# Interleaved row layout for the stacked keys and queries, with fewer stacking DMAs, zeroed query stacks and a shorter warm-up

A Trainium2 kernel in raw Bass, reviewed for correctness before it was run.

## The reference

~~~python
import numpy as np
import jax
import jax.numpy as jnp
def _softmax(x, axis=-1):
    return jax.nn.softmax(x, axis=axis)
def _gelu(x):
    return jax.nn.gelu(x, approximate=True)
def _silu(x):
    return jax.nn.silu(x)
def _sigmoid(x):
    return jax.nn.sigmoid(x)
def _layernorm(x, axis=-1, eps=1e-05):
    m = jnp.mean(x, axis=axis, keepdims=True)
    v = jnp.var(x, axis=axis, keepdims=True)
    return (x - m) / jnp.sqrt(v + eps)
def _scatter_add(tgt, idx, src, axis=0):
    return tgt.at[idx].add(src)
def _segment_sum(src, seg, n):
    return jax.ops.segment_sum(src, seg, n)
kernel_name = 'mk_xattn_ffn_d1_seqx_r8_356559'
def setup_inputs(seed: int=0):
    np.random.seed(seed)
    _w = jnp.asarray
    def _rec_inputs():
        import jax
        import jax.numpy as jnp
        _rk = jax.random.key(seed)
        x = -0.000125 + 0.9999 * jax.random.normal(jax.random.fold_in(_rk, 1), (4, 256, 256), jnp.float32)
        _lenS = 256 - jax.random.randint(jax.random.fold_in(_rk, 7), (4,), 0, max(1, 256 // 4) + 1, jnp.int32)
        _lenS2 = 256 - jax.random.randint(jax.random.fold_in(_rk, 8), (4,), 0, max(1, 256 // 4) + 1, jnp.int32)
        _ctx_2048P = jax.random.normal(jax.random.fold_in(_rk, 11), (4, 16, 256), jnp.float32)
        _ctx_2048c = jax.random.dirichlet(jax.random.fold_in(_rk, 511), 0.3 * jnp.ones((16,), jnp.float32), (4, 256))
        _ctx_2048t = jnp.einsum('bsk,bkd->bsd', _ctx_2048c, _ctx_2048P)
        _ctx_2048t = _ctx_2048t * jax.lax.rsqrt(jnp.mean(jnp.square(_ctx_2048t)) + 1e-12) * 0.953939
        ctx_2048 = 4.13588e-05 + 0.999923 * (_ctx_2048t + 0.3 * jax.random.normal(jax.random.fold_in(_rk, 611), (4, 256, 256), jnp.float32))
        return (x, ctx_2048)
    x, ctx_2048 = _rec_inputs()
    def _L0_xattn_setup():
        import jax, jax.numpy as jnp
        import numpy as np
        D_MODEL = 256
        NUM_HEADS = 16
        HEAD_DIM = D_MODEL // NUM_HEADS
        key = jax.random.key(seed)
        ks = jax.random.split(key, 10)
        B, S, T = (4, 512, 128)
        s = 1.0 / np.sqrt(D_MODEL)
        inp = {'query': jax.random.normal(ks[0], (B, S, D_MODEL), jnp.float32), 'key_value': jax.random.normal(ks[1], (B, T, D_MODEL), jnp.float32), 'Wq': jax.random.normal(ks[2], (D_MODEL, D_MODEL), jnp.float32) * s, 'bq': jnp.zeros((D_MODEL,), jnp.float32), 'Wk': jax.random.normal(ks[3], (D_MODEL, D_MODEL), jnp.float32) * s, 'bk': jnp.zeros((D_MODEL,), jnp.float32), 'Wv': jax.random.normal(ks[4], (D_MODEL, D_MODEL), jnp.float32) * s, 'bv': jnp.zeros((D_MODEL,), jnp.float32), 'Wo': jax.random.normal(ks[5], (D_MODEL, D_MODEL), jnp.float32) * s, 'bo': jnp.zeros((D_MODEL,), jnp.float32)}
        return inp
    _L0_xattn_all = _L0_xattn_setup()
    _L0_xattn_in = {k: v for k, v in _L0_xattn_all.items() if k in ('Wq', 'bq', 'Wk', 'bk', 'Wv', 'bv', 'Wo', 'bo')}
    del _L0_xattn_all
    def _L0_ffn_setup():
        import jax, jax.numpy as jnp
        import numpy as np
        B, S, H = (4, 256, 256)
        E = 8
        F = H // E
        TOPK = 2
        LORA_R = 16
        LORA_SCALE = 1.0
        key = jax.random.key(seed)
        ks = jax.random.split(key, 7)
        x = jax.random.normal(ks[0], (B, S, H), dtype=jnp.float32)
        G = jax.random.normal(ks[1], (H, E), dtype=jnp.float32)
        gate_w = jax.random.normal(ks[2], (E, F, H), dtype=jnp.float32) * np.float32(np.sqrt(2.0 / H))
        up_w = jax.random.normal(ks[3], (E, F, H), dtype=jnp.float32) * np.float32(np.sqrt(2.0 / H))
        down_w = jax.random.normal(ks[4], (E, H, F), dtype=jnp.float32) * np.float32(np.sqrt(2.0 / F))
        lora_A = jax.random.normal(ks[5], (E, LORA_R, H), dtype=jnp.float32) * np.float32(np.sqrt(2.0 / H))
        lora_B = jax.random.normal(ks[6], (E, H, LORA_R), dtype=jnp.float32) * np.float32(np.sqrt(2.0 / LORA_R))
        return {'x': x, 'G': G, 'gate_w': gate_w, 'up_w': up_w, 'down_w': down_w, 'lora_A': lora_A, 'lora_B': lora_B}
    _L0_ffn_all = _L0_ffn_setup()
    _L0_ffn_in = {k: v for k, v in _L0_ffn_all.items() if k in ('G', 'gate_w', 'up_w', 'down_w', 'lora_A', 'lora_B')}
    del _L0_ffn_all
    return {'x': x, 'ctx_2048': ctx_2048, 'L0_xattn_Wq': _L0_xattn_in['Wq'], 'L0_xattn_bq': _L0_xattn_in['bq'], 'L0_xattn_Wk': _L0_xattn_in['Wk'], 'L0_xattn_bk': _L0_xattn_in['bk'], 'L0_xattn_Wv': _L0_xattn_in['Wv'], 'L0_xattn_bv': _L0_xattn_in['bv'], 'L0_xattn_Wo': _L0_xattn_in['Wo'], 'L0_xattn_bo': _L0_xattn_in['bo'], 'L0_ffn_G': _L0_ffn_in['G'], 'L0_ffn_gate_w': _L0_ffn_in['gate_w'], 'L0_ffn_up_w': _L0_ffn_in['up_w'], 'L0_ffn_down_w': _L0_ffn_in['down_w'], 'L0_ffn_lora_A': _L0_ffn_in['lora_A'], 'L0_ffn_lora_B': _L0_ffn_in['lora_B']}
def reference(x, ctx_2048, L0_xattn_Wq, L0_xattn_bq, L0_xattn_Wk, L0_xattn_bk, L0_xattn_Wv, L0_xattn_bv, L0_xattn_Wo, L0_xattn_bo, L0_ffn_G, L0_ffn_gate_w, L0_ffn_up_w, L0_ffn_down_w, L0_ffn_lora_A, L0_ffn_lora_B):
    import jax
    import jax.numpy as jnp
    def _L0_xattn_ref(query, key_value, Wq, bq, Wk, bk, Wv, bv, Wo, bo):
        import jax, jax.numpy as jnp
        import numpy as np
        D_MODEL = 256
        NUM_HEADS = 16
        HEAD_DIM = D_MODEL // NUM_HEADS
        B, S, _ = query.shape
        T = key_value.shape[1]
        Q = query @ Wq.T + bq
        K = key_value @ Wk.T + bk
        V = key_value @ Wv.T + bv
        Q = Q.reshape(B, S, NUM_HEADS, HEAD_DIM).transpose(0, 2, 1, 3)
        K = K.reshape(B, T, NUM_HEADS, HEAD_DIM).transpose(0, 2, 1, 3)
        V = V.reshape(B, T, NUM_HEADS, HEAD_DIM).transpose(0, 2, 1, 3)
        scale = 1.0 / np.sqrt(HEAD_DIM).astype(np.float32)
        scores = jnp.einsum('bhsd,bhtd->bhst', Q, K) * scale
        attn = jax.nn.softmax(scores, axis=-1)
        ctx = jnp.einsum('bhst,bhtd->bhsd', attn, V)
        ctx = ctx.transpose(0, 2, 1, 3).reshape(B, S, D_MODEL)
        return ctx @ Wo.T + bo
    def _L0_ffn_ref(x, G, gate_w, up_w, down_w, lora_A, lora_B):
        import jax, jax.numpy as jnp
        import numpy as np
        B, S, H = (4, 256, 256)
        E = 8
        F = H // E
        TOPK = 2
        LORA_R = 16
        LORA_SCALE = 1.0
        scores = jax.nn.softmax(jnp.einsum('bsh,he->bse', x, G), axis=-1)
        value, indices = jax.lax.top_k(scores, TOPK)
        onehot = jax.nn.one_hot(indices, E, dtype=value.dtype)
        w = jnp.einsum('bsk,bske->bse', value, onehot)
        gate = jax.nn.silu(jnp.einsum('bsh,efh->bsef', x, gate_w))
        up = jnp.einsum('bsh,efh->bsef', x, up_w)
        gated = gate * up
        out = jnp.einsum('bsef,bse,ehf->bsh', gated, w, down_w)
        lr = jnp.einsum('bsh,erh->bser', x, lora_A)
        out = out + LORA_SCALE * jnp.einsum('bser,bse,ehr->bsh', lr, w, lora_B)
        return out
    x = x + _L0_xattn_ref(_layernorm(x, axis=-1), ctx_2048, L0_xattn_Wq, L0_xattn_bq, L0_xattn_Wk, L0_xattn_bk, L0_xattn_Wv, L0_xattn_bv, L0_xattn_Wo, L0_xattn_bo)
    x = x + _L0_ffn_ref(_layernorm(x, axis=-1), L0_ffn_G, L0_ffn_gate_w, L0_ffn_up_w, L0_ffn_down_w, L0_ffn_lora_A, L0_ffn_lora_B)
    return x
_drawn_inputs = setup_inputs
def setup_inputs(seed=0):
    import zlib
    import numpy as np
    out = dict(_drawn_inputs(seed))
    spreads = {'L0_xattn_bq': (0.0, 0.1),
     'L0_xattn_bk': (0.0, 0.1),
     'L0_xattn_bv': (0.0, 0.1),
     'L0_xattn_bo': (0.0, 0.1)}
    factors = {}
    for name, (base, spread) in spreads.items():
        noise = np.random.default_rng([zlib.crc32(name.encode()), seed]).standard_normal(out[name].shape)
        drawn = base * np.exp(spread * noise) if base else spread * noise
        out[name] = jnp.asarray(drawn.astype(out[name].dtype))
    for name, factor in factors.items():
        out[name] = (out[name] * factor).astype(out[name].dtype)
    return out
~~~

## The kernel before

This version passed the check below.

Parts that the change does not touch are left out, as marked.

~~~python
from contextlib import ExitStack
import concourse.bass as bass
from concourse import mybir
F32 = mybir.dt.float32
F32R = mybir.dt.float32r
ALU = mybir.AluOpType
ACT = mybir.ActivationFunctionType
AX = mybir.AxisListType
P = 128
B, S, T, D = 4, 256, 256, 256
HEADS = 16
HD = D // HEADS
PAIRS = HEADS // 2
E, F, R = 8, 32, 16
EF, ER = E * F, E * R
KT = D // P
ST = S // P
TT = T // P
QUAD = 32
GROUPS = HEADS // 4
BLK = S // QUAD
EPS = 1e-5
SCALE = HD ** -0.5
NSTACK = 3
NBANK = 8
NWARM = 24
NPAIR = 4
HALF = P // 2
ROWS = 3 * HD
WHOLE = {("k", 0), ("q", 0), ("v", 0)}
ON_POOL = {("x2T", 0), ("x2T", 1), ("x2T", 2), ("weigh", 0), ("weigh", 1), ("weigh", 2),
           ("ctx", 1), ("ctx", 2), ("ctx", 3), ("k", 2), ("k", 3), ("q", 2), ("q", 3)}
ON_ACT = {("norm1", 1), ("norm1", 2), ("norm1", 3), ("norm2", 0), ("norm2", 1), ("norm2", 2)}
ORDERS = {
    "tensor": """
        k:0@0 v:0@1 xT:0@2 q:0@0 xT:1@1 k:1@2 v:1@3 v:2@0 q:1@1 v:3@0 max:0.0@2 max:0.1@4 max:0.2@6 bias:0@1
        xT:2@2 k:2@3 max:0.3@4 k:3@1 max:0.4@2 max:0.5@6 max:0.6@4 max:0.7@2 q:2@6 xT:3@7 max:1.0@4 mrow:0@2
        max:1.1@2 max:1.2@4 q:3@1 max:1.3@2 max:1.4@6 attn:0.0@4 attn:0.1@2 max:1.5@4 attn:0.2@6 u:0.0@1
        max:1.6@2 attn:0.3@4 max:1.7@6 attn:0.4@2 u:0.1@1 mrow:1@4 attn:0.5@6 attn:0.6@2 attn:0.7@4 max:2.0@6
        u:1.0@1 max:2.1@2 max:2.2@6 attn:1.0@4 u:1.1@1 max:2.3@2 attn:1.1@4 max:2.4@6 attn:1.2@4 max:2.5@2
        u:2.0@0 max:2.6@6 attn:1.3@4 max:2.7@2 attn:1.4@4 attn:1.5@6 u:2.1@0 mrow:2@2 attn:1.6@4 max:3.0@6
        u:3.0@1 max:3.1@2 max:3.2@4 attn:1.7@6 attn:2.0@2 attn:2.1@6 u:3.1@1 attn:2.2@4 attn:2.3@2 o:0@0
        attn:2.4@4 attn:2.5@6 attn:2.6@2 u:4.0@1 u:4.1@1 o:1@0 attn:2.7@4 x2T:0@1 max:3.3@6 max:3.4@2 u:5.0@0
        max:3.5@4 max:3.6@6 u:5.1@0 max:3.7@2 glu1:0@1 glu0:0@4 x2T:1@5 mrow:3@2 low:0@3 o:2@0 attn:3.0@2
# ... lines 45 to 49 left out
    "scalar": """
        biases c:0 obias wk wv k:0 wq xT:0 norm1:1 v:0 q:0 qhi:0 k:1 v:1 xT:1 qlo:0 v:2 q:1 norm1:2 xT:2 k:2
        wf norm1:3 k:3 xT:3 mrow:0 q:2 q:3 attn:0.0-4 mrow:1 attn:0.5-7 attn:1.0 v:3 attn:1.1-5 mrow:2
        attn:1.6-7 attn:2.0-5 norm2:0 attn:2.6-7 x2T:0 norm2:1 glu0:0 glu1:0 mrow:3 x2T:1 low:0 exps:0
        attn:3.0-1 glu0:1 attn:3.2-3 norm2:2 low:1 exps:1 attn:3.4-6 glu1:1 lT:0 attn:3.7 hT:0 x2T:2 low:2
        hT:1 exps:2 lT:1 glu0:2 glu1:2 x2T:3 low:3 lT:2 exps:3 glu0:3 hT:2 glu1:3 lT:3 hT:3
    """,
    "vector": """
        minus:0 ln1:0 wk ln1:1 norm1:0 k:0 wv wq q:0 ln1:2 xT:1 k:1 q:1 max:0.0-1 bias:0 xT:2 max:0.2-3 ln1:3
        max:0.4-7 max:1.0 xT:3 max:1.1-7 u:0 max:2.0-7 u:1 max:3.0-2 u:2 u:3 o:0 ln2:0 u:4 o:1 ln2:1
        max:3.3-7 u:5 glu0:0 glu1:0 route1:0 route2:0 o:2 ln2:2 route3:0 glu0:1 route1:1 route2:1 route3:1
        u:6 glu1:1 u:7 down:0 o:3 ln2:3 route1:2 route2:2 norm2:3 glu0:2 route3:2 glu1:2 x2T:3 down:1
        route1:3 route2:3 route3:3 glu0:3 glu1:3 weigh:3 down:2 down:3
    """,
    "gpsimd": """
        ones minus:1 minus:2 ln1:0 ln1:1 ctx:1 consts ctx:2 ctx:3 ln1:2 xo:0 xo:1 k:2 ln1:3 wf k:3 q:2 q:3
        ln2:0 xo:2 xo:3 x2T:0 ln2:1 x2T:1 ln2:2 weigh:0 weigh:1 x2T:2 ln2:3 weigh:2
    """,
    "sync": """
        x:0 wk x:1 wv c:1 wq khi:0 c:2 c:3 x:2 klo:0 outs khi:1 qhi:1 x:3 wf klo:1 qlo:1 khi:2 mstack:0 klo:2
        qhi:2 qlo:2 mstack:1 qhi:3 khi:3 qlo:3 klo:3 mstack:2 mstack:3 out:0 out:1 out:2 out:3
    """,
}
def plan(engine):
    stages = []
    for word in ORDERS[engine].split():
        word, _, bank = word.partition("@")
        name, _, at = word.partition(":")
        item, _, steps = at.partition(".")
        first, _, last = (steps or "0").partition("-")
        stages += [(name, int(item or 0), i, bank) for i in range(int(first), int(last or first) + 1)]
    return stages
def xattn_moe_kernel(nc, x, ctxT, wattn, wffn, woT, wdown, loraB, biases, bo, out):
    WORK, PAIR, BEFORE, used, last = {}, {}, {}, [0] * NBANK, [None] * NBANK
    for name, b, i, at in plan("tensor"):
        bank = int(at)
        if name in ("max", "attn"):
            me, mine = (name, PAIRS * b + i), (bank, bank + 1)
            PAIR[me] = bank
        else:
            me, mine = (name, b), (bank,)
            if me in WORK:
# ... lines 92 to 97 left out
    WEIGHTS = {name: (n, slice(n * D, (n + 1) * D)) for n, name in enumerate(("wk", "wq", "wv"))}
    def turn_of(order, name):
        return [b for n, b, _, _ in order if n == name]
    HI_TURN = {name: n + 1 for n, name in enumerate(n for n, _, _, _ in plan("scalar") if n in WEIGHTS)}
    LO_TURN = {name: n + 1 for n, name in enumerate(n for n, _, _, _ in plan("vector") if n in WEIGHTS)}
    with ExitStack() as ctx:
        def sb(name, shape, dt=F32):
            return ctx.enter_context(nc.sbuf_tensor(name, shape, dt))
        def sem(name):
            return ctx.enter_context(nc.semaphore(name))
        unit = [ctx.enter_context(nc.psum_tensor(f"unit{i}", [P, 2, 2, S], F32)) for i in range(NBANK // 2)]
        work = [unit[i // 2][:, i % 2] for i in range(NBANK)]
        WA, WF = 3 * D, 2 * EF + ER + E
        wa_hi, wa_lo = sb("wa_hi", [P, KT, WA], F32R), sb("wa_lo", [P, KT, WA], F32R)
        wf_hi, wf_lo = sb("wf_hi", [P, KT, WF], F32R), sb("wf_lo", [P, KT, WF], F32R)
        wo = sb("wo", [P, KT, D])
        wd = sb("wd", [P, EF // P, D])
        lb = sb("lb", [P, D])
        bias_sb, bo_sb = sb("bias_sb", [P, 3 * KT]), sb("bo_sb", [P, D])
        bq_sb, bk_sb, bv_sb = (bias_sb[:, n * KT:(n + 1) * KT] for n in range(3))
        ident = sb("ident", [P, P])
        earlier = sb("earlier", [P, E, E])
        mhalf = sb("mhalf", [P, ST])
        xs = sb("xs", [P, B, ST, D])
        xo = sb("xo", [P, 2, ST, D])
        cT = sb("cT", [P, 2, KT, T])
        cT_hi, cT_lo = sb("cT_hi", [P, 2, KT, T], F32R), sb("cT_lo", [P, 2, KT, T], F32R)
        stats = sb("stats", [P, 2, B, ST, 6])
        mv = sb("mv", [P, 2, B, ST, 2])
# ... lines 127 to 129 left out
        xn = sb("xn", [P, 2, ST, D])
        xT_hi, xT_lo = sb("xT_hi", [P, 2, KT, S], F32R), sb("xT_lo", [P, 2, KT, S], F32R)
        k_hi, k_lo = sb("k_hi", [P, 2, KT, T], F32R), sb("k_lo", [P, 2, KT, T], F32R)
        q_hi, q_lo = sb("q_hi", [P, 2, KT, S], F32R), sb("q_lo", [P, 2, KT, S], F32R)
        vaug = sb("vaug", [P, 3, TT, HEADS, QUAD])
        kstack = [sb(f"kstack{i}", [P, PAIRS, T], F32R) for i in range(NSTACK)]
        qstack = [sb(f"qstack{i}", [P, PAIRS, S], F32R) for i in range(NSTACK)]
        rowmax = sb("rowmax", [P, 2, ST, 2, PAIRS])
        mT = sb("mT", [HEADS, 2, S], F32R)
        probs = sb("probs", [P, NPAIR, 2, TT, S])
        flat_probs = probs[:].rearrange("p n j t s -> p (n j t s)")
        wa = flat_probs[:, 0:KT * WA].rearrange("p (k o) -> p k o", k=KT)
        wf = flat_probs[:, KT * WA:KT * (WA + WF)].rearrange("p (k o) -> p k o", k=KT)
        uT = sb("uT", [P, 2, BLK, QUAD])
        rden = sb("rden", [P, 2, BLK])
        un = sb("un", [P, 2, BLK, 2, HD])
        attnT = sb("attnT", [P, 2, 2, S])
        x2 = xs
# ... lines 148 to 152 left out
        esum, einv = sb("esum", [P, ST]), sb("einv", [P, ST])
        wexp = sb("wexp", [P, 2, ST, E])
        th = sb("th", [P, 2, ST, EF])
        hid = sb("hid", [P, 2, ST, EF])
        hidT = sb("hidT", [P, EF // P, S])
        lw = sb("lw", [P, 2, ST, ER])
        lT = sb("lT", [P, S])
        res = sb("res", [P, 2, ST, D])
        x_in = [sem(f"x_in{b}") for b in range(B)]
        c_in = [sem(f"c_in{b}") for b in range(B)]
        wk_in, wq_in, wv_in, wf_in = sem("wk_in"), sem("wq_in"), sem("wv_in"), sem("wf_in")
        bias_in, out_bias_in = sem("bias_in"), sem("out_bias_in")
        wo_in, wd_in = sem("wo_in"), sem("wd_in")
        consts, earlier_ready = sem("consts"), sem("earlier_ready")
        kminus = [sem(f"kminus{i}") for i in range(NSTACK)]
        vones = sem("vones")
        wa_hi_ready, wa_lo_ready = sem("wa_hi_ready"), sem("wa_lo_ready")
        wf_hi_ready, wf_ready = sem("wf_hi_ready"), sem("wf_ready")
        work_ready = [sem(f"work_ready{i}") for i in range(NBANK)]
        work_free = [sem(f"work_free{i}") for i in range(NBANK)]
        moments = [sem(f"moments{w}") for w in (1, 2)]
        rstd_ready = [sem(f"rstd_ready{w}") for w in (1, 2)]
        shift_ready = [sem(f"shift_ready{w}") for w in (1, 2)]
        xn_ready = [sem(f"xn_ready{w}") for w in (1, 2)]
        dve_chain, pool_chain = sem("dve_chain"), sem("pool_chain")
        hi_ready = [sem(f"hi_ready{w}") for w in (1, 2)]
        c_ready = [sem(f"c_ready{b}") for b in range(B)]
        khi_ready, qhi_ready = sem("khi_ready"), sem("qhi_ready")
        k_stacked = [sem(f"k_stacked{i}") for i in range(NSTACK)]
        q_stacked = [sem(f"q_stacked{i}") for i in range(NSTACK)]
        m_stacked = [sem(f"m_stacked{i}") for i in range(NSTACK)]
        pool_parts = {name: sem(f"{name}_parts") for name in ("xT", "x2T", "k", "q")}
        s_ready, max_done = sem("s_ready"), sem("max_done")
# ... lines 186 to 201 left out
        def wait_banks(engine, stage):
            for name, n in BEFORE[stage]:
                if name == "max":
                    engine.wait_ge(max_done, n + 1)
                elif name == "attn":
                    engine.wait_ge(exp_done, n + 1)
                else:
                    wait_freed(engine, name, n)
        def wait_parts(engine, name, b):
            if (name, b) in ON_POOL:
                engine.wait_ge(pool_parts[name], pooled(name, b))
            else:
                wait_freed(engine, name, b)
        def wait_summed(engine, group):
            if group % 2:
                wait_made(engine, "u", group // 2)
            else:
                engine.wait_ge(pv_first, group // 2 + 1)
        def wait_stacked(engine, stacked, b):
            engine.wait_ge(stacked[b % NSTACK], 96 * (b // NSTACK + 1))
        def weigh(engine, b):
            engine.wait_ge(weights_ready, b + 1)
            for st in ("glu0", "glu1"):
                wait_freed(engine, st, b)
            for t in range(ST):
                units = hid[:, b % 2, t].rearrange("p (e f) -> p e f", e=E)
                ins = engine.tensor_tensor(units, units, wexp[:, b % 2, t].unsqueeze(2).to_broadcast([P, E, F]), ALU.mult)
            ins.then_inc(weighed, 1)
            if b >= 2:
                wait_made(engine, "lT", b - 2)
            for t in range(ST):
                ins = engine.tensor_tensor(lw[:, b % 2, t].rearrange("p (e r) -> p e r", e=E),
                                           low[:, b % 2, t, 0:ER].rearrange("p (e r) -> p e r", e=E),
                                           wexp[:, b % 2, t].unsqueeze(2).to_broadcast([P, E, R]), ALU.mult)
            ins.then_inc(weighed, 1)
        def load_x(engine, b):
            engine.dma_start(xs[:, b], x[b].rearrange("(t p) d -> p t d", p=P)).then_inc(x_in[b], 16)
        def load_context(engine, b):
            if b >= 2:
                if ("v", b - 2) in WHOLE:
                    wait_made(engine, "v", b - 2)
                if ("k", b - 2) in WHOLE:
                    wait_made(engine, "k", b - 2)
                if ("k", b - 2) not in WHOLE or ("v", b - 2) not in WHOLE:
                    engine.wait_ge(c_ready[b - 2], 1)
            engine.dma_start(cT[:, b % 2], ctxT[b].rearrange("(k p) t -> p k t", p=P)).then_inc(c_in[b], 16)
        def load_weights(engine, name):
            n, at = WEIGHTS[name]
            view = wattn.rearrange("(k p) o -> p k o", p=P)
            engine.dma_start(wa[:, :, at], view[:, :, at]).then_inc((wk_in, wq_in, wv_in)[n], 16)
        def stack_rows(engine, stack, parts, g, j, stacked):
            lo = HALF * j + HD * g
            engine.dma_start(stack[lo:lo + HD].bitcast(F32).rearrange("r (q k) t -> r q (k t)", k=KT),
                             parts[HALF * j:HALF * (j + 1)].bitcast(F32).rearrange("p k t -> p (k t)")).then_inc(stacked, 16)
        def stack_keys_hi(engine, b):
            i = b % NSTACK
            if b < NSTACK:
                engine.wait_ge(kminus[i], 1)
            else:
                engine.wait_ge(t_ready, PAIRS * (b - NSTACK + 1))
            engine.wait_ge(khi_ready, b + 1)
            for g in (0, 1):
                for j in range(2):
                    stack_rows(engine, kstack[i], k_hi[:, b % 2], g, j, k_stacked[i])
        def stack_keys_lo(engine, b):
            wait_parts(engine, "k", b)
            for j in range(2):
                stack_rows(engine, kstack[b % NSTACK], k_lo[:, b % 2], 2, j, k_stacked[b % NSTACK])
        def stack_queries_hi(engine, b):
            i = b % NSTACK
            if b >= NSTACK:
                engine.wait_ge(t_ready, PAIRS * (b - NSTACK + 1))
            engine.wait_ge(qhi_ready, b + 1)
            for g in (0, 2):
                for j in range(2):
                    stack_rows(engine, qstack[i], q_hi[:, b % 2], g, j, q_stacked[i])
        def stack_queries_lo(engine, b):
            wait_parts(engine, "q", b)
            for j in range(2):
                stack_rows(engine, qstack[b % NSTACK], q_lo[:, b % 2], 1, j, q_stacked[b % NSTACK])
        def stage_dma(engine, name, b):
            if name == "x":
                load_x(engine, b)
            if name == "c":
                load_context(engine, b)
            if name in WEIGHTS:
                load_weights(engine, name)
            if name == "biases":
                engine.dma_start(bias_sb[:], biases).then_inc(bias_in, 16)
            if name == "obias":
                engine.dma_start(bo_sb[:], bo.partition_broadcast(P)).then_inc(out_bias_in, 16)
            if name == "wf":
                engine.dma_start(wf, wffn.rearrange("(k p) o -> p k o", p=P)).then_inc(wf_in, 16)
            if name == "outs":
                engine.dma_start(wo[:], woT).then_inc(wo_in, 16)
                engine.dma_start(wd[:], wdown.rearrange("(k p) o -> p k o", p=P)).then_inc(wd_in, 16)
                engine.dma_start(lb[:], loraB).then_inc(wd_in, 16)
            if name == "khi":
                stack_keys_hi(engine, b)
            if name == "klo":
                stack_keys_lo(engine, b)
            if name == "qhi":
                stack_queries_hi(engine, b)
            if name == "qlo":
                stack_queries_lo(engine, b)
            if name == "mstack":
                wait_freed(engine, "mrow", b)
                for j in range(2):
                    row = HALF * j + ROWS
                    engine.dma_start(qstack[b % NSTACK][row:row + 1].bitcast(F32),
                                     mT[PAIRS * j:PAIRS * (j + 1), b % 2].bitcast(F32)).then_inc(m_stacked[b % NSTACK], 16)
            if name == "out":
                wait_freed(engine, "down", b)
                engine.dma_start(out[b].rearrange("(t p) d -> p t d", p=P), res[:, b % 2]).then_inc(stored[b], 16)
        def split_context(engine, b, link):
            engine.wait_ge(c_in[b], 16)
            if b >= 2:
                for reader in ("k", "v"):
                    if (reader, b - 2) not in WHOLE:
                        wait_made(engine, reader, b - 2)
            link(engine.tensor_scalar(cT_hi[:, b % 2], cT[:, b % 2], 1.0, None, ALU.mult))
            engine.tensor_tensor(cT_lo[:, b % 2], cT[:, b % 2], cT_hi[:, b % 2].bitcast(F32), ALU.subtract)\
                .then_inc(c_ready[b], 1)
            engine.wait_ge(c_ready[b], 1)
        block = ctx.enter_context(nc.Block())
        @block.sync
        def _(sp):
# ... lines 329 to 333 left out
        def _(pool):
            chain = [0]
            def link(ins):
                chain[0] += 1
                ins.then_inc(pool_chain, 1)
                pool.wait_ge(pool_chain, chain[0])
            pool.memset(mhalf[:], -0.5).then_inc(consts, 1)
            link(pool.memset(ident[:], 0.0))
            pool.affine_select(out=ident[:], in_=ident[:], compare_op=ALU.not_equal, fill=1.0, base=0,
                               pattern=[[-1, P]], channel_multiplier=1).then_inc(consts, 1)
            pool.wait_ge(consts, 2)
            def other_constants():
                link(pool.memset(earlier[:], 1.0))
# ... lines 347 to 349 left out
            for name, b, i, _ in plan("gpsimd"):
                if name in ("ln1", "ln2"):
                    w = int(name == "ln2")
                    pool.wait_ge(moments[w], b + 1)
# ... lines 354 to 362 left out
                if name in ("xT", "x2T", "k", "q"):
                    hi, lo = {"xT": (xT_hi[:, 0], xT_lo[:, 0]), "x2T": (xT_hi[:, 1], xT_lo[:, 1]),
                              "k": (k_hi[:, b % 2], k_lo[:, b % 2]), "q": (q_hi[:, b % 2], q_lo[:, b % 2])}[name]
                    wait_freed(pool, name, b)
                    if name in ("k", "q") and b >= 2:
                        wait_stacked(pool, k_stacked if name == "k" else q_stacked, b - 2)
                    pool.tensor_tensor(lo, whole[name][:], hi.bitcast(F32), ALU.subtract).then_inc(pool_parts[name], 1)
                    pool.wait_ge(pool_parts[name], pooled(name, b))
                if name == "weigh":
                    weigh(pool, b)
                    pool.wait_ge(weighed, 2 * b + 2)
                if name == "ctx":
                    split_context(pool, b, link)
                if name == "wf":
                    pool.wait_ge(wf_hi_ready, 1)
                    pool.tensor_tensor(wf_lo[:], wf, wf_hi[:].bitcast(F32), ALU.subtract).then_inc(wf_ready, 1)
                    pool.wait_ge(wf_ready, 1)
                if name == "minus":
                    pool.memset(kstack[b][:].bitcast(F32), -1.0).then_inc(kminus[b], 1)
                    pool.wait_ge(kminus[b], 1)
                if name == "ones":
                    for n in range(3):
                        pool.memset(vaug[:, n, :, :, HD:QUAD], 1.0).then_inc(vones, 1)
                    pool.wait_ge(vones, 3)
                if name == "consts":
                    other_constants()
                if name == "xo":
                    wait_freed(pool, "bias", 0)
                    if b >= 2:
                        pool.wait_ge(moments[1], b - 1)
                    for t in range(ST):
                        pool.tensor_tensor(xo[:, b % 2, t], xs[:, b, t], bo_sb[:], ALU.add).then_inc(xo_ready, 1)
                    pool.wait_ge(xo_ready, ST * (b + 1))
        @block.scalar
        def _(act):
            for name, b, i, _ in plan("scalar"):
                if name in ("c", "x", "biases", "obias", "load_wv", "khi", "klo", "qhi", "qlo", "mstack"):
                    stage_dma(act, "wv" if name == "load_wv" else name, b)
                if name in WEIGHTS:
                    n, at = WEIGHTS[name]
                    act.wait_ge((wk_in, wq_in, wv_in)[n], 16)
                    act.copy(wa_hi[:, :, at], wa[:, :, at]).then_inc(wa_hi_ready, 1)
                if name == "wf":
                    act.wait_ge(wf_in, 16)
                    act.copy(wf_hi[:], wf).then_inc(wf_hi_ready, 1)
                if name in ("norm1", "norm2"):
                    w = int(name == "norm2")
                    act.wait_ge(shift_ready[w], sum((name, n) in ON_ACT for n in range(b + 1)))
                    if b:
                        wait_made(act, "x2T" if w else "xT", b - 1)
                    for t in range(ST):
                        ins = act.activation(xn[:, w, t], xs[:, b, t], ACT.Identity, bias=shift[:, w, b, t:t + 1],
                                             scale=rstd[:, w, b, t:t + 1])
                    ins.then_inc(xn_ready[w], 1)
                if name in ("xT", "x2T"):
                    w = int(name == "x2T")
                    wait_made(act, name, b)
                    if b:
                        for reader in ("low", "glu0", "glu1") if w else ("q",):
                            wait_made(act, reader, b - 1)
                    if name == "xT" and ("q", b) in WHOLE:
                        act.copy(whole[name][:], work[WORK[name, b][0]][:]).then_inc(work_free[WORK[name, b][0]], 1)
                    else:
                        bank, turn = WORK[name, b]
                        if (name, b) in ON_POOL and pooled(name, b) > 1:
# ... lines 428 to 433 left out
                if name in ("k", "q"):
                    bank, turn = WORK[name, b]
                    dst, bias, done, stacked = (k_hi, bk_sb, khi_ready, k_stacked) if name == "k" else \
                        (q_hi, bq_sb, qhi_ready, q_stacked)
                    wait_made(act, name, b)
                    act.wait_ge(bias_in, 16)
                    if b >= 2:
                        wait_stacked(act, stacked, b - 2)
                    if pooled(name, b) > 1:
                        act.wait_ge(pool_parts[name], pooled(name, b) - 1)
                    for o in range(KT):
                        ins = act.activation(dst[:, b % 2, o], work[bank][:, o], ACT.Identity, bias=bias[:, o:o + 1])
                    ins.then_inc(done, 1)
                    if (name, b) in ON_POOL:
                        for o in range(KT):
                            ins = act.activation(whole[name][:, o], work[bank][:, o], ACT.Identity, bias=bias[:, o:o + 1])
                        ins.then_inc(work_free[bank], 1)
                if name == "v":
                    bank, turn = WORK[name, b]
                    wait_made(act, name, b)
                    if b >= 3:
                        wait_summed(act, GROUPS * (b - 2) - 1)
                    act.copy(vaug[:, b % 3, :, :, 0:HD], work[bank][:].rearrange("p t (h d) -> p t h d", d=HD))\
                        .then_inc(work_free[bank], 1)
                if name == "mrow":
                    bank, turn = WORK[name, b]
                    wait_made(act, name, b)
                    if b >= 2:
                        act.wait_ge(m_stacked[(b - 2) % NSTACK], 32 * ((b - 2) // NSTACK + 1))
                    act.copy(mT[:, b % 2], work[bank][0:HEADS, 0]).then_inc(work_free[bank], 1)
                if name == "attn":
                    n = PAIRS * b + i
                    act.wait_ge(t_ready, n + 1)
                    if n == 0:
                        act.wait_ge(wa_lo_ready, len(LO_TURN))
                        act.wait_ge(wf_ready, 1)
                        for raw in ("k", "q", "v"):
                            wait_made(act, raw, 0)
                    if n >= NPAIR:
                        wait_summed(act, (n - NPAIR) // 2)
                    act.activation(probs[:, n % NPAIR], unit[PAIR[name, n] // 2][:], ACT.Exp, scale=SCALE).then_inc(exp_done, 1)
                if name == "low":
                    bank, turn = WORK[name, b]
                    wait_made(act, name, b)
# ... lines 478 to 490 left out
                if name in ("hT", "lT"):
# ... lines 492 to 495 left out
                    if name == "hT":
                        act.copy(hidT[:], work[bank][:]).then_inc(work_free[bank], 1)
                    else:
                        act.copy(lT[:], work[bank][:, 0]).then_inc(work_free[bank], 1)
        @block.vector
        def _(dve):
# ... lines 502 to 515 left out
            for name, b, i, _ in plan("vector"):
                if (name, b) in WORK:
                    bank, turn = WORK[name, b]
                if name == "minus":
                    dve.memset(kstack[b][:].bitcast(F32), -1.0).then_inc(kminus[b], 1)
                if name == "ctx":
                    split_context(dve, b, link)
                if name == "ln1":
                    dve.wait_ge(x_in[b], 16)
                    moments_of(xs[:, b], 0, b)
# ... lines 526 to 530 left out
                if name in ("norm1", "norm2"):
                    w = int(name == "norm2")
                    src = x2[:, b] if w else xs[:, b]
                    dve.wait_ge(rstd_ready[w], b + 1)
                    if b:
                        wait_made(dve, "x2T" if w else "xT", b - 1)
                    for t in range(ST):
                        ins = dve.tensor_scalar(xn[:, w, t], src[:, t], mv[:, w, b, t, 0:1], rstd[:, w, b, t:t + 1],
# ... lines 539 to 545 left out
                if name in ("k", "q"):
                    hi, lo, bias, up, stacked = (k_hi, k_lo, bk_sb, khi_ready, k_stacked) if name == "k" else \
                        (q_hi, q_lo, bq_sb, qhi_ready, q_stacked)
                    if b >= 2:
                        wait_stacked(dve, stacked, b - 2)
                    dve.wait_ge(up, b + 1)
                    for o in range(KT):
# ... lines 553 to 577 left out
                if name == "o":
                    wait_made(dve, "o", b)
                    dve.wait_ge(xo_ready, ST * (b + 1))
                    dve.tensor_tensor(x2[:, b], work[bank][:], xo[:, b % 2], ALU.add).then_inc(work_free[bank], 1)
                if name == "ln2":
                    wait_freed(dve, "o", b)
# ... lines 584 to 630 left out
        def _(pe):
# ... lines 632 to 637 left out
            xp = (xT_hi, xT_lo)
            pe.wait_ge(consts, 2)
            for _ in range(NWARM):
                pe.matmul(unit[3][:, 0, 0, 0:P], ident[:], ident[:], start=True, stop=True)
            for name, b, i, at in plan("tensor"):
# ... lines 643 to 655 left out
                if name == "k":
                    if raw:
                        pe.wait_ge(wk_in, 16)
                        pe.wait_ge(c_in[b], 16)
                        for o in range(KT):
                            ins = product(dst[:, o], lambda _, k: wa[:, k, o * P:(o + 1) * P], lambda _, k: cT[:, b % 2, k],
                                          ((0, 0),))
                    else:
                        pe.wait_ge(wa_lo_ready, LO_TURN["wk"])
                        pe.wait_ge(c_ready[b], 1)
                        for o in range(KT):
                            ins = product(dst[:, o], lambda i, k: wap[i][:, k, o * P:(o + 1) * P],
                                          lambda j, k: cp[j][:, b % 2, k])
                    ins.then_inc(work_ready[bank], 1)
                if name == "q":
                    wait_parts(pe, "xT", b)
                    if raw:
                        pe.wait_ge(wq_in, 16)
                        for o in range(KT):
                            ins = product(dst[:, o], lambda _, k: wa[:, k, D + o * P:D + (o + 1) * P],
                                          lambda _, k: whole["xT"][:, k], ((0, 0),))
                    else:
                        pe.wait_ge(wa_lo_ready, LO_TURN["wq"])
                        for o in range(KT):
                            ins = product(dst[:, o], lambda i, k: wap[i][:, k, D + o * P:D + (o + 1) * P],
                                          lambda j, k: xp[j][:, 0, k])
                    ins.then_inc(work_ready[bank], 1)
                if name == "v":
                    if raw:
                        pe.wait_ge(wv_in, 16)
                        pe.wait_ge(c_in[b], 16)
                        for t in range(TT):
                            ins = product(dst[:, t], lambda _, k: cT[:, b % 2, k, t * P:(t + 1) * P],
                                          lambda _, k: wa[:, k, 2 * D:3 * D], ((0, 0),))
                    else:
                        pe.wait_ge(wa_lo_ready, LO_TURN["wv"])
                        pe.wait_ge(c_ready[b], 1)
# ... lines 693 to 696 left out
                if name == "bias":
                    pe.wait_ge(wo_in, 16)
                    pe.wait_ge(bias_in, 16)
                    for k in range(KT):
                        ins = pe.matmul(dst[:, 0], bv_sb[:, k:k + 1].to_broadcast([P, P]), wo[:, k],
                                        start=(k == 0), stop=(k == KT - 1))
                    ins.then_inc(work_ready[bank], 1)
                if name == "max":
                    n = PAIRS * b + i
                    if i == 0:
                        wait_stacked(pe, k_stacked, b)
                        wait_stacked(pe, q_stacked, b)
                    wait_banks(pe, (name, n))
                    dst = unit[PAIR[name, n] // 2]
                    ks, qs = kstack[b % NSTACK], qstack[b % NSTACK]
                    for t in range(ST):
                        for j in range(2):
                            rows = slice(HALF * j, HALF * j + ROWS)
                            ins = pe.matmul(dst[:, j, t], qs[rows, i, t * P:(t + 1) * P], ks[rows, i],
                                            start=True, stop=True)
                    ins.then_inc(s_ready, 1)
                if name == "mrow":
                    pe.wait_ge(max_done, PAIRS * (b + 1))
                    for t in range(ST):
                        ins = pe.transpose(dst[0:HEADS, 0, t * P:(t + 1) * P],
                                           rowmax[:, b % 2, t].rearrange("p j c -> p (j c)"), ident[:])
                    ins.then_inc(work_ready[bank], 1)
                if name == "attn":
                    n = PAIRS * b + i
                    wait_banks(pe, (name, n))
                    dst = unit[PAIR[name, n] // 2]
                    if i == 0:
                        pe.wait_ge(m_stacked[b % NSTACK], 32 * (b // NSTACK + 1))
                    ks, qs = kstack[b % NSTACK], qstack[b % NSTACK]
                    for t in range(TT):
                        for j in range(2):
                            rows = slice(HALF * j, HALF * j + ROWS + 1)
                            ins = pe.matmul(dst[:, j, t], ks[rows, i, t * P:(t + 1) * P], qs[rows, i],
                                            start=True, stop=True)
                    ins.then_inc(t_ready, 1)
                if name == "u":
                    of, g = b // 2, 2 * (b % 2) + i
                    pe.wait_ge(exp_done, PAIRS * of + 2 * g + 2)
                    if g == 0:
                        wait_freed(pe, "v", of)
                        pe.wait_ge(vones, 3)
                    for t in range(TT):
                        for j in range(4):
                            n = PAIRS * of + 2 * g + j // 2
                            ins = pe.matmul(dst[QUAD * j:QUAD * (j + 1), i], vaug[:, of % 3, t, 4 * g + j],
                                            probs[:, n % NPAIR, j % 2, t], start=(t == 0), stop=(t == TT - 1),
                                            tile_position=(0, QUAD * j))
                    ins.then_inc(work_ready[bank] if i else pv_first, 1)
                if name == "o":
                    pe.wait_ge(wo_in, 16)
# ... lines 752 to 757 left out
                if name in ("low", "glu0", "glu1"):
                    pe.wait_ge(wf_ready, 1)
                    wait_parts(pe, "x2T", b)
                    if name == "low":
                        for t in range(ST):
                            ins = product(dst[:, t], lambda i, k: xp[i][:, 1, k, t * P:(t + 1) * P],
                                          lambda j, k: wfp[j][:, k, WF - D:WF])
                    else:
                        t = int(name[3])
                        ins = product(dst[:].rearrange("p o f -> p (o f)"),
# ... lines 768 to 792 left out
def kernel(**inputs):
# ... lines 794 to 797 left out
    flat = lambda w: w.reshape(-1, w.shape[-1]).T
    stacked = lambda w: w.reshape(-1, 4, 2, 2, HD).transpose(0, 2, 3, 4, 1).reshape(-1, D)
    wo = a["L0_xattn_Wo"].T.reshape(2, 2, 4, HD, D).transpose(2, 1, 3, 0, 4)
    arrays = {
# ... lines 802 to 815 left out
    for name, v in arrays.items():
        arrays[name] = v = np.ascontiguousarray(v)
        args.append(nc.dram_tensor(name, v.shape, mybir.dt.from_np(v.dtype), kind="ExternalInput").ap())
    args.append(nc.dram_tensor("out", [B, S, D], F32, kind="ExternalOutput").ap())
# ... lines 820 to 823 left out
~~~

## The change

The three split-precision parts of the keys and queries are now interleaved, part `g` on every fourth partition, so one DMA covering all 128 source partitions replaces two half-width ones. The spare row of each group of four holds -1 in the key stack and 0 in the query stack, and the last spare row of each half carries the row maximum, so the contraction grows to 63 rows for the maximum pass and 64 for the attention pass. The row maxima of both halves go in one DMA, and semaphore targets shrink to match. GpSimd zeroes the query stacks at the start, its early work is reordered around that, and the warm-up is halved.

~~~diff
--- before.py
+++ after.py
@@ -22,12 +22,12 @@
 EPS = 1e-5
 SCALE = HD ** -0.5
 NSTACK = 3
 NBANK = 8
-NWARM = 24
+NWARM = 12
 NPAIR = 4
 HALF = P // 2
-ROWS = 3 * HD
+ROWS = 4 * HD - 1
 WHOLE = {("k", 0), ("q", 0), ("v", 0)}
 ON_POOL = {("x2T", 0), ("x2T", 1), ("x2T", 2), ("weigh", 0), ("weigh", 1), ("weigh", 2),
            ("ctx", 1), ("ctx", 2), ("ctx", 3), ("k", 2), ("k", 3), ("q", 2), ("q", 3)}
 ON_ACT = {("norm1", 1), ("norm1", 2), ("norm1", 3), ("norm2", 0), ("norm2", 1), ("norm2", 2)}
@@ -61,9 +61,9 @@
         u:6 glu1:1 u:7 down:0 o:3 ln2:3 route1:2 route2:2 norm2:3 glu0:2 route3:2 glu1:2 x2T:3 down:1
         route1:3 route2:3 route3:3 glu0:3 glu1:3 weigh:3 down:2 down:3
     """,
     "gpsimd": """
-        ones minus:1 minus:2 ln1:0 ln1:1 ctx:1 consts ctx:2 ctx:3 ln1:2 xo:0 xo:1 k:2 ln1:3 wf k:3 q:2 q:3
+        zero:0 ln1:0 minus:1 ones ln1:1 zero:1 minus:2 zero:2 ctx:1 consts ctx:2 ctx:3 ln1:2 xo:0 xo:1 k:2 ln1:3 wf k:3 q:2 q:3
         ln2:0 xo:2 xo:3 x2T:0 ln2:1 x2T:1 ln2:2 weigh:0 weigh:1 x2T:2 ln2:3 weigh:2
     """,
     "sync": """
         x:0 wk x:1 wv c:1 wq khi:0 c:2 c:3 x:2 klo:0 outs khi:1 qhi:1 x:3 wf klo:1 qlo:1 khi:2 mstack:0 klo:2
@@ -164,8 +164,9 @@
         bias_in, out_bias_in = sem("bias_in"), sem("out_bias_in")
         wo_in, wd_in = sem("wo_in"), sem("wd_in")
         consts, earlier_ready = sem("consts"), sem("earlier_ready")
         kminus = [sem(f"kminus{i}") for i in range(NSTACK)]
+        qzero = [sem(f"qzero{i}") for i in range(NSTACK)]
         vones = sem("vones")
         wa_hi_ready, wa_lo_ready = sem("wa_hi_ready"), sem("wa_lo_ready")
         wf_hi_ready, wf_ready = sem("wf_hi_ready"), sem("wf_ready")
         work_ready = [sem(f"work_ready{i}") for i in range(NBANK)]
@@ -217,9 +218,9 @@
                 wait_made(engine, "u", group // 2)
             else:
                 engine.wait_ge(pv_first, group // 2 + 1)
         def wait_stacked(engine, stacked, b):
-            engine.wait_ge(stacked[b % NSTACK], 96 * (b // NSTACK + 1))
+            engine.wait_ge(stacked[b % NSTACK], 48 * (b // NSTACK + 1))
         def weigh(engine, b):
             engine.wait_ge(weights_ready, b + 1)
             for st in ("glu0", "glu1"):
                 wait_freed(engine, st, b)
@@ -248,38 +249,35 @@
         def load_weights(engine, name):
             n, at = WEIGHTS[name]
             view = wattn.rearrange("(k p) o -> p k o", p=P)
             engine.dma_start(wa[:, :, at], view[:, :, at]).then_inc((wk_in, wq_in, wv_in)[n], 16)
-        def stack_rows(engine, stack, parts, g, j, stacked):
-            lo = HALF * j + HD * g
-            engine.dma_start(stack[lo:lo + HD].bitcast(F32).rearrange("r (q k) t -> r q (k t)", k=KT),
-                             parts[HALF * j:HALF * (j + 1)].bitcast(F32).rearrange("p k t -> p (k t)")).then_inc(stacked, 16)
+        def stack_rows(engine, stack, parts, g, stacked):
+            engine.dma_start(stack[g:P:4].bitcast(F32).rearrange("s (q k) t -> s q (k t)", k=KT),
+                             parts.bitcast(F32).rearrange("p k t -> p (k t)")).then_inc(stacked, 16)
         def stack_keys_hi(engine, b):
             i = b % NSTACK
             if b < NSTACK:
                 engine.wait_ge(kminus[i], 1)
             else:
                 engine.wait_ge(t_ready, PAIRS * (b - NSTACK + 1))
             engine.wait_ge(khi_ready, b + 1)
             for g in (0, 1):
-                for j in range(2):
-                    stack_rows(engine, kstack[i], k_hi[:, b % 2], g, j, k_stacked[i])
+                stack_rows(engine, kstack[i], k_hi[:, b % 2], g, k_stacked[i])
         def stack_keys_lo(engine, b):
             wait_parts(engine, "k", b)
-            for j in range(2):
-                stack_rows(engine, kstack[b % NSTACK], k_lo[:, b % 2], 2, j, k_stacked[b % NSTACK])
+            stack_rows(engine, kstack[b % NSTACK], k_lo[:, b % 2], 2, k_stacked[b % NSTACK])
         def stack_queries_hi(engine, b):
             i = b % NSTACK
-            if b >= NSTACK:
+            if b < NSTACK:
+                engine.wait_ge(qzero[i], 1)
+            else:
                 engine.wait_ge(t_ready, PAIRS * (b - NSTACK + 1))
             engine.wait_ge(qhi_ready, b + 1)
             for g in (0, 2):
-                for j in range(2):
-                    stack_rows(engine, qstack[i], q_hi[:, b % 2], g, j, q_stacked[i])
+                stack_rows(engine, qstack[i], q_hi[:, b % 2], g, q_stacked[i])
         def stack_queries_lo(engine, b):
             wait_parts(engine, "q", b)
-            for j in range(2):
-                stack_rows(engine, qstack[b % NSTACK], q_lo[:, b % 2], 1, j, q_stacked[b % NSTACK])
+            stack_rows(engine, qstack[b % NSTACK], q_lo[:, b % 2], 1, q_stacked[b % NSTACK])
         def stage_dma(engine, name, b):
             if name == "x":
                 load_x(engine, b)
             if name == "c":
@@ -305,12 +303,10 @@
             if name == "qlo":
                 stack_queries_lo(engine, b)
             if name == "mstack":
                 wait_freed(engine, "mrow", b)
-                for j in range(2):
-                    row = HALF * j + ROWS
-                    engine.dma_start(qstack[b % NSTACK][row:row + 1].bitcast(F32),
-                                     mT[PAIRS * j:PAIRS * (j + 1), b % 2].bitcast(F32)).then_inc(m_stacked[b % NSTACK], 16)
+                engine.dma_start(qstack[b % NSTACK][ROWS:P:HALF].bitcast(F32), mT[:, b % 2].bitcast(F32))\
+                    .then_inc(m_stacked[b % NSTACK], 16)
             if name == "out":
                 wait_freed(engine, "down", b)
                 engine.dma_start(out[b].rearrange("(t p) d -> p t d", p=P), res[:, b % 2]).then_inc(stored[b], 16)
         def split_context(engine, b, link):
@@ -379,8 +375,11 @@
                     pool.wait_ge(wf_ready, 1)
                 if name == "minus":
                     pool.memset(kstack[b][:].bitcast(F32), -1.0).then_inc(kminus[b], 1)
                     pool.wait_ge(kminus[b], 1)
+                if name == "zero":
+                    pool.memset(qstack[b][:].bitcast(F32), 0.0).then_inc(qzero[b], 1)
+                    pool.wait_ge(qzero[b], 1)
                 if name == "ones":
                     for n in range(3):
                         pool.memset(vaug[:, n, :, :, HD:QUAD], 1.0).then_inc(vones, 1)
                     pool.wait_ge(vones, 3)
@@ -458,9 +457,9 @@
                 if name == "mrow":
                     bank, turn = WORK[name, b]
                     wait_made(act, name, b)
                     if b >= 2:
-                        act.wait_ge(m_stacked[(b - 2) % NSTACK], 32 * ((b - 2) // NSTACK + 1))
+                        act.wait_ge(m_stacked[(b - 2) % NSTACK], 16 * ((b - 2) // NSTACK + 1))
                     act.copy(mT[:, b % 2], work[bank][0:HEADS, 0]).then_inc(work_free[bank], 1)
                 if name == "attn":
                     n = PAIRS * b + i
                     act.wait_ge(t_ready, n + 1)
@@ -725,9 +724,9 @@
                     n = PAIRS * b + i
                     wait_banks(pe, (name, n))
                     dst = unit[PAIR[name, n] // 2]
                     if i == 0:
-                        pe.wait_ge(m_stacked[b % NSTACK], 32 * (b // NSTACK + 1))
+                        pe.wait_ge(m_stacked[b % NSTACK], 16 * (b // NSTACK + 1))
                     ks, qs = kstack[b % NSTACK], qstack[b % NSTACK]
                     for t in range(TT):
                         for j in range(2):
                             rows = slice(HALF * j, HALF * j + ROWS + 1)
~~~

## The check

The check is the build for the chip, then a run in the instruction-level simulator with its race detector on. The run must end, and the outputs must be finite and agree with the reference within bounds. The ways it can end:

A. it passes
B. a data race: two accesses to the same memory (SBUF, PSUM or DRAM) that nothing orders, a PSUM bank conflict among them
C. a semaphore race: a wait that different increments can meet, or an increment or clear that is not ordered with a wait and can change what the wait sees
D. deadlock or hang: instructions wait on each other for ever, whether the build finds the cycle, the simulator stops, or the run times out
E. NaN or inf turns up in an output or on the way
F. wrong values: finite, but they differ from the reference by more than the check allows
G. a read of memory that was never written or still holds another tile's data, or an access out of bounds
H. the build refuses the kernel: no space, an operand or instruction that the hardware rules do not allow, or a check of the builder such as low-precision accumulation
I. the chip stops the program with an error

## The review, before the run

**Row mapping.** The old code put source partition `64j + 4r + q` on stack row `64j + 16g + r`. The new destination `stack[g:P:4]` has 32 rows, each split into four runs of 512. DMA element order therefore gives `p = 4s + q` and row `4s + g`. With `s = 16j + r` that is row `64j + 4r + g`, so head half `j` stays in its own 64 partitions and the host layout needs no change. Keys use `g` = 0, 1 (hi) and 2 (lo); queries use 0, 2 (hi) and 1 (lo). The products are still hi·hi, hi·lo and lo·hi.

**Spare rows.** Rows `4r + 3` hold -1 in `kstack` and 0 in `qstack`. The maximum pass reads 63 rows, `64j` to `64j + 62`, so the 15 spare rows add zero and the maximum row is excluded. The attention pass reads 64 rows; row 63 or 127 adds `-1 * m`. When batch 3 reuses slot 0, the DMAs overwrite only residues 0 to 2, so the zeros and -1s survive. The stale maximum in rows 63 and 127 is not read before `mstack:3` replaces it.

**Maximum row DMA.** `qstack[...][ROWS:P:HALF]` selects rows 63 and 127, giving [2, 8, 256]. The source `mT[:, b % 2]` is [16, 256] in order `j*8 + i`, from the `p j c -> p (j c)` view. The order matches, and unequal shapes with equal counts were already used.

**Semaphore counts.** Each batch makes three key DMAs and three query DMAs, so 48 per use. Slot 0 reaches 96 with batch 3, and `48 * (b // NSTACK + 1)` gives 96. `m_stacked` gets 16 per use; both the PE wait and the ScalarE wait before rewriting `mT` use 16. Batch 3 increments slot 0 only after `t_ready` reaches 8, after PE has passed its batch 0 wait, so no wait can be met by foreign increments.

**Order of the zeroing.** `stack_queries_hi` waits on `qzero[i]` for batches 0 to 2 and on `t_ready` for batch 3. `stack_queries_lo` has no such wait, but every `qlo:b` follows `qhi:b` on the same issuing engine (scalar for batch 0, sync for the rest). PE reads the spare rows after `q_stacked`, whose DMAs were issued after the `qzero` wait. The key stack already relied on this chain. `mstack` comes after the maximum pass, so it also follows the memset.

**Concurrent DMAs.** The `g` = 0 and `g` = 1 transfers interleave partitions but share no byte. A detector using bounding ranges could object. The earlier version already had GpSimd writing `vaug[..., HD:QUAD]` and ScalarE writing `vaug[..., 0:HD]`, but ScalarE's wait on `shift_ready` in `norm1:1` comes between them, so its pass does not settle this.

**GpSimd order and deadlock.** `zero:0` waits only on itself. `ln1:0` and `ln1:1` need `x:0` and `x:1`, which lead the sync list, and VectorE moments, which do not depend on `minus:1`, `ones` or the zeros. Sync blocks at `c:3` until `ctx:1`; everything GpSimd does before `ctx:1` depends only on loads issued earlier. `qhi:1` and `khi:1` come later still. No cycle appears.

**Hardware rules.** Matmul operands start at partitions 0 and 64 with at most 64 rows, and an odd row count (49) was already in use. The two halves write different banks. The partition step of 4 or 64 appears only in DMA patterns and only in dim 0; the Trainium skill's SBUF page limits dim 0 to one row for compute engines, and its DMA page objects only to later dims that step partitions.

**Other.** The memset through `.bitcast(F32)` copies the existing `kstack` idiom. Three extra semaphores leave the visible total below the 256 on the core, of which some are reserved. `NWARM = 12` only drops warm-up writes of an unread product.

The least trusted place is the strided partition slice with an uneven span (`1:128:4`, `63:128:64`): it relies on the builder rounding the count up and on the detector treating partition strides exactly.

Chances: A 87%, B 4%, C 1%, D 1%, E 1%, F 2%, G 1%, H 3%, I 0%.

Forecast: A.

## The result

The version passed the check. It also gave the right result on a Trainium2 chip.

## Which parts matter

Each of these was run through the same check:

- the change without its part at lines 309 to 383 (from `for j in range(2):`) of the kernel before: deadlocked ("DeadlockException: Deadlock detected! / simulate(): machine quiescent with 14 timeline(s) still parked — deadlock: /   core 0 I-1072: parked on SemWait { wait: SyncWait { sync_type: semaphore, id: 138, ant_name: Some("work_free1"), wait_mode: sem_ge_imm, wait_value: Some(2), wait_reg: None }, receive_overhead_ns: 12 }")
- the change without its part at lines 462 to 729 (from `act.wait_ge(m_stacked[(b - 2) % NSTACK], 32 * ((b - 2) // NSTACK + 1))`) of the kernel before: deadlocked ("DeadlockException: Deadlock detected! / simulate(): machine quiescent with 28 timeline(s) still parked — deadlock: /   core 0 I-102: parked on SemWait { wait: SyncWait { sync_type: semaphore, id: 141, ant_name: Some("work_free4"), wait_mode: sem_ge_imm, wait_value: Some(1), wait_reg: None }, receive_overhead_ns: 0 }")

## Why

**Row layout.** `stack[g:P:4]` has 32 rows of four 512-element runs, and the source has 128 partitions of 512. In element order, source partition `4s + q` lands on row `4s + g`. With `s = 16j + r`, that is row `64j + 4r + g`, so each head half stays in its own 64 partitions. Keys use `g` = 0 and 1 (hi) and 2 (lo); queries use 0 and 2 (hi) and 1 (lo). The three products are unchanged.

**Spare rows.** Rows `4r + 3` hold -1 in the key stack and 0 in the query stack. `ROWS = 4 * HD - 1` makes the maximum pass read 63 rows, so 15 spare products add zero and rows 63 and 127 are left out. The attention pass reads one row more and subtracts the maximum. A value of 64 for `ROWS` would bring rows 63 and 127 into the first pass, and `ROWS:P:HALF` would then select row 64 alone (not run).

**Zeros.** `engine.wait_ge(qzero[i], 1)` orders the memset before the hi stacking. Each `qlo:b` follows `qhi:b` in the same queue, and `mstack` follows the maximum pass. For batch 3 the wait on `t_ready` reaching 8 means batch 0's attention matmuls have read slot 0. Those DMAs touch residues 0 to 2 only, so the other zeros survive.

**The first run** left out the `zero` handler and the merged maximum-row DMA. Then nothing increments `qzero`. In the scalar list, `v:0 q:0 qhi:0 k:1 v:1 xT:1`, the holder is `qhi:0`, parked on `qzero[0]`; the read of `xT:1` comes after it. In the tensor list bank 1 goes to `v:0`, then `xT:1`, then `q:1`. So `work_free1` can reach 1 and not 2, which matches the reported wait on 2. Which engine owns I-1072 is not printed. The run ended before any unzeroed row could be read, so it does not show what missing zeros alone would do.

**The second run** kept the old `m_stacked` targets of 32. PE's `attn:0.0` precedes `mrow:1@4` in the tensor list, and waits for 32 where one merged DMA gives 16. The second 16 on slot 0 comes only with `mstack:3`, which needs later PE work. `mrow:1` is the first non-pair user of bank 4, so `work_free4` stays at 0. In the sync list `mstack:1` comes before `mstack:3`; its wait for `mrow:1` to be freed fits the reported wait on 1. PE holds, and sync waits.

**Other counts.** Three DMAs of 16 give the 48 in `wait_stacked`; slot 0 reaches 96 only with batch 3. Leaving 96 would stop PE at `max:0.0` (not run).

**GpSimd order.** `zero:0` now leads the list and waits only on its own memset. `zero:1` and `zero:2` precede `ctx:1`, which sync needs to get past `c:3`; `khi:1` and `qhi:1` come after that.

**Not settled.** No run isolates `NWARM`, the row stride, the 48 or the GpSimd order. The pass shows that the detector accepted the interleaved DMAs, not how it compares their ranges. The first run left out two edits together, so the DMA merge is not tested by itself.

## On a chip

The version gave the right result on a Trainium2 chip, which covers the strided partition slices there, but one correct result does not prove the absence of a race under other timing. Three DMAs share each stacking semaphore; the Trainium skill's DMA page says only a full count shows that data has landed, and the code waits for the whole 48. Whether the shorter warm-up or fewer DMAs save time is not shown.

## The review in hindsight

The forecast was right. The deciding steps were the row arithmetic ("row `4s + g`"), which showed that the host layout still fits, and the count of three DMAs per stack against 48 and one against 16. Both runs with a part left out bear on places the review had traced: the `qzero` wait in `stack_queries_hi` and the two `m_stacked` waits.

The order trace was thinner. It followed sync and GpSimd but did not walk the scalar list, where `qhi:0` stands before `k:1`, `v:1` and `xT:1` and now depends on `zero:0`. The conclusion held because `zero:0` is first on GpSimd, yet the first run's message, traced back through the code, fits this scalar wait as the place where a missing increment stops the kernel.

The doubt about strided partitions in the detector was left open at 4%, and the review said so.

## What to carry to other kernels

When several DMAs are merged into one, recount every wait on their semaphore, including those on other engines; here the two waits left at 32 against increments of 16 deadlocked the kernel. When a new initialisation is guarded by a new semaphore, check that the stage that increments it is present and comes early enough, and walk every queue that gains the wait. The parked wait a deadlock message prints may be several stages away from the missing increment, so follow the queues back from it in code order.
